# A change to a kernel

A Trainium2 kernel in raw Bass. Each change is traced through the code before it is run; then its result is given, and at the end why.

## The inputs

From the reference program:

~~~python
kernel_name = 'mk_adj_preln_d1_adj_r2_1bf779'
_drawn_inputs = setup_inputs
def setup_inputs(seed: int=0):
    np.random.seed(seed)
    _w = jnp.asarray
    def _rec_inputs():
        import jax
        import jax.numpy as jnp
        _gk = jax.random.key(seed)
        x = 0.0002141 + 1 * jax.random.normal(jax.random.fold_in(_gk, 1), (128, 64, 384), jnp.float32)
        _a = jax.random.bernoulli(jax.random.fold_in(_gk, 2), 0.125, (128, 64, 64))
        _a = jnp.logical_or(_a, jnp.swapaxes(_a, -1, -2))
        _a = jnp.logical_or(_a, jnp.eye(64, dtype=bool))
        adj = _a.astype(jnp.int32)
        return (x, adj)
    x, adj = _rec_inputs()
    def _L0_gnn_setup():
        import jax, jax.numpy as jnp
        import numpy as np
        B, S, HID, DEP, DS, NTYPES = (8, 128, 384, 64, 384, 45)
        NEG = -1000000000.0
        key = jax.random.key(seed)
        ks = jax.random.split(key, 10)
        sc = lambda fan_in: 1.0 / np.sqrt(fan_in)
        return {'h': jax.random.normal(ks[0], (B, S, HID), dtype=jnp.float32), 'dep_type_matrix': jax.random.randint(ks[1], (B, S, S), 0, NTYPES), 'dep_emb_table': jax.random.normal(ks[2], (NTYPES, DEP), dtype=jnp.float32), 'W1_w': jax.random.normal(ks[3], (HID + DEP, DS), dtype=jnp.float32) * sc(HID + DEP), 'W1_b': jnp.zeros((DS,), dtype=jnp.float32), 'W2_w': jax.random.normal(ks[4], (HID + DEP, DS), dtype=jnp.float32) * sc(HID + DEP), 'W2_b': jnp.zeros((DS,), dtype=jnp.float32), 'gcn_w': jax.random.normal(ks[5], (HID, HID), dtype=jnp.float32) * sc(HID), 'gcn_b': jnp.zeros((HID,), dtype=jnp.float32), 'Wo_w': jax.random.normal(ks[6], (DS, HID), dtype=jnp.float32) * sc(DS), 'Wo_b': jnp.zeros((HID,), dtype=jnp.float32)}
    _L0_gnn_all = _L0_gnn_setup()
    _L0_gnn_in = {k: v for k, v in _L0_gnn_all.items() if k in ('dep_emb_table', 'W1_w', 'W1_b', 'W2_w', 'W2_b', 'gcn_w', 'gcn_b', 'Wo_w', 'Wo_b')}
    del _L0_gnn_all
    return {'x': x, 'adj': adj, 'L0_gnn_dep_emb_table': _L0_gnn_in['dep_emb_table'], 'L0_gnn_W1_w': _L0_gnn_in['W1_w'], 'L0_gnn_W1_b': _L0_gnn_in['W1_b'], 'L0_gnn_W2_w': _L0_gnn_in['W2_w'], 'L0_gnn_W2_b': _L0_gnn_in['W2_b'], 'L0_gnn_gcn_w': _L0_gnn_in['gcn_w'], 'L0_gnn_gcn_b': _L0_gnn_in['gcn_b'], 'L0_gnn_Wo_w': _L0_gnn_in['Wo_w'], 'L0_gnn_Wo_b': _L0_gnn_in['Wo_b']}
def setup_inputs(seed=0):
    import zlib
    import numpy as np
    out = dict(_drawn_inputs(seed))
    spreads = {'L0_gnn_W1_b': (0.0, 0.1),
     'L0_gnn_W2_b': (0.0, 0.1),
     'L0_gnn_gcn_b': (0.0, 0.1),
     'L0_gnn_Wo_b': (0.0, 0.1)}
    factors = {}
    for name, (base, spread) in spreads.items():
        noise = np.random.default_rng([zlib.crc32(name.encode()), seed]).standard_normal(out[name].shape)
        drawn = base * np.exp(spread * noise) if base else spread * noise
        out[name] = jnp.asarray(drawn.astype(out[name].dtype))
    for name, factor in factors.items():
        out[name] = (out[name] * factor).astype(out[name].dtype)
    return out
~~~

## The kernel

This version passes the check below. Parts that the changes do not touch are left out, as marked.

~~~python
import concourse.bass as bass
from concourse import mybir
from contextlib import ExitStack
def gnn_layer_program(nc, x, adj, emb, W1, b1, W2, b2, gcn_w, gcn_b, Wo, bo, out):
    f32, f16, i32 = mybir.dt.float32, mybir.dt.float16, mybir.dt.int32
    ALU, ACT, AX = mybir.AluOpType, mybir.ActivationFunctionType, mybir.AxisListType
    P = 128
    GRAPHS, S, D = x.shape
    NT, DE = emb.shape
    DC = D // P
    KT = 4
    GT = P // S
    N = KT * P
    HALF = GRAPHS // GT // 2
    NSUP = GRAPHS * S // N
# ... lines 16 to 31 left out
    x_rows = x.rearrange("(s k g) i d -> s (g i) k d", s=NSUP, k=KT, g=GT)
    out_rows = out.rearrange("(s k g) i d -> s (g i) k d", s=NSUP, k=KT, g=GT)
    adj_rows = adj.rearrange("(t g) i j -> (g i) t j", g=GT)
    ctx = ExitStack()
    with ctx:
# ... lines 37 to 77 left out
        wo_hi = sb("wo_hi", [P, DC, D], f16)
        wo_lo = sb("wo_lo", [P, DC, D], f16)
        x_all = sb("x_all", [P, NSUP, KT, D])
        adj_all = sb("adj_all", [P, NSUP * KT, S], i32)[:, :, :]
# ... lines 82 to 85 left out
        w1_raw, w2_raw, w1T = (x_all[:, NSUP - 4 + n, 0:DC, :] for n in range(3))
        w1_dep, w2_dep = (x_all[0:DE + 1, NSUP - 4 + n, DC, :] for n in range(2))
        w2T = wider(NSUP - 1)
        wo_raw = x_all[:, NSUP - 10, 0:DC, :]
# ... lines 90 to 97 left out
        first = {name: sb(f"first_{name}", [P, KT])[:, :] for name in ("gap", "sum", "var", "root", "sq")}
# ... lines 99 to 108 left out
        g_parts = sb("g_parts", [P, DC, KT * GT, 2, S], f16)
        hg_hi = sb("hg_hi", [P, KT, D], f16)
        hg_lo = sb("hg_lo", [P, KT, D], f16)
        hg_parts = sb("hg_parts", [P, KT, GT, D], f16)
# ... lines 113 to 122 left out
        attT_all = sb("attT_all", [P, KT, 2, GT, S], f16)
        attT_parts = attT_all[:, :, 0, :, :]
        attT_hi = attT_all[:, :, 1, :, :]
        z_hi = sb("z_hi", [P, DC, N], f16)
        z_lo = sb("z_lo", [P, DC, N], f16)
        norm_scratch = wider(NSUP - 7)
        QUARTER = HALF * S // 2
        type_scratch = [x_all[:, NSUP - n, :, :].rearrange("p k d -> p (k d)")[:, 0:QUARTER] for n in (9, 8, 6, 5)]
        ty_x, ty_h, ty_hT_flat, ty_misc = (x_all[:, NSUP - 8 + n, :, :].rearrange("p k d -> p (k d)")
                                           for n in range(4))
        ty_x = ty_x.rearrange("p (k d) -> p k d", k=KT)
        ty_h = ty_h.rearrange("p (k d) -> p k d", k=KT)
        ty_hT = ty_hT_flat.rearrange("p (c n) -> p c n", c=DC)
        ty_stage = ty_misc[:, 0:DC * P].rearrange("p (c n) -> p c n", c=DC)
        ty_equal = ty_misc[:, DC * P:DC * P + KT * S].rearrange("p (k j) -> p k j", k=KT)
        ty_term = ty_misc[:, DC * P + KT * S:DC * P + 2 * KT * S].rearrange("p (k j) -> p k j", k=KT)
        ty_types = ty_misc[:, DC * P + 2 * KT * S:DC * P + 3 * KT * S].bitcast(i32)\
                   .rearrange("p (k j) -> p k j", k=KT)
        ty_emb = sb("ty_emb", [NT, DE])
        ty_embT = sb("ty_embT", [DE + 1, NT])
        ty_pT = sb("ty_pT", [P, DC, NT])
        ty_qT = sb("ty_qT", [P, DC, NT])
        ty_pqT = sb("ty_pqT", [P, DC, NT])
        ty_vec = x_all[:, NSUP - 9, 0, 0:2 * DC * NT].rearrange("p (v c n) -> p v c n", v=2, c=DC)
        ty_pq = sb("ty_pq", [P, NT])
        ty_value = sb("ty_value", [P, NT])
        ty_row = x_all[:, NSUP - 9, 1, 0:KT * NT].rearrange("p (k n) -> p k n", k=KT)
        ty_stats6 = sb("ty_stats6", [P, KT, 6])
# ... lines 151 to 157 stand in the diff
        WARM_UP = 10
        EARLY_WIDE = 2
        SPREAD, BOUND = 64, 2 * DC
        HALF_TILES = 2
        NORM_ROWS, NORM_WIDE = slice(0, 2 * P), slice(2 * P, 2 * P + 2)
        score_bank = bank[6][:, :].rearrange("p (k g j) -> p k g j", k=KT, g=GT)
        attT_bank = bank[7][:, :].bitcast(f16)[:, 0:N].rearrange("p (k g i) -> p k g i", k=KT, g=GT)
        scores = bank[7][:, N // 2:N].rearrange("p (k j) -> p k j", k=KT)
        early_bank = [[bank[b][:, :].rearrange("p (k t) -> p k t", k=KT) for b in banks] for banks in EARLY_BANK]
        g_bank = [bank[b][:, :].rearrange("p (q i) -> p q i", i=S) for b in G_BANK]
        pq_bank, pair_bank = (bank[b][:, :].rearrange("p (n w) -> p n w", w=SPREAD) for b in (6, 7))
        names = """score_copied summed masked hg_moved attT_copied attT_cleared ident16_made weighted
            att_high att_spread_made att_cleared attT_landed w1_loaded w2_loaded dep_loaded gcn_loaded wo_loaded bo_loaded adj_loaded
            adj_rest_loaded gcn_b_loaded x_loaded ident_zeroed e_one e_loaded ident_made ones_made
            w_transposed w_copied w2_copied pq_projected q_copied m_done norm_made
            x1_loaded top_step third_token bound_ready bound_wide norm_rows norms_top norms_wide type_sums type_row type_step wo_scale_ready scale_step weight_scales_ready
            m_scale_ready m_high m_split gw_high gw_split gw_vector wo_high wo_split
            types_known early_t early_high early_low coef_step pairs_done pairs_copied pair_bias_made consts_made bias_made stats_ready coef_ready h_ready h_split
            hT_landed g_done g_copied g_high g_split hg_done hg_high hg_split s_done scored
            maxed exp_bias_ready exp_done inverted att_ready attT_done attT_high z_done z_copied z_high
            z_split o_done o_added x_biased stored ty_emb_loaded ty_pe_setup ty_dve_setup ty_free ty_loaded
            ty_stats_ready ty_coef_ready ty_h_ready ty_t_done ty_hT_ready ty_rows_done ty_rows_ready
            ty_staged ty_column_done ty_dve_step ty_equal_done ty_term_done ty_added ty_base_made row_ready""".split()
        sems = {n: sem(n) for n in names}
        (score_copied, summed, masked, hg_moved, attT_copied, attT_cleared, ident16_made, weighted,
         att_high, att_spread_made, att_cleared, attT_landed, w1_loaded, w2_loaded, dep_loaded, gcn_loaded, wo_loaded, bo_loaded, adj_loaded,
         adj_rest_loaded, gcn_b_loaded, x_loaded, ident_zeroed, e_one, e_loaded, ident_made,
         ones_made, w_transposed, w_copied, w2_copied, pq_projected, q_copied, m_done, norm_made,
# ... lines 186 to 188 left out
         hT_landed, g_done, g_copied, g_high, g_split, hg_done, hg_high, hg_split, s_done,
         scored, maxed, exp_bias_ready, exp_done, inverted, att_ready, attT_done, attT_high, z_done, z_copied,
         z_high, z_split, o_done, o_added, x_biased, stored, ty_emb_loaded, ty_pe_setup, ty_dve_setup, ty_free,
         ty_loaded, ty_stats_ready, ty_coef_ready, ty_h_ready, ty_t_done, ty_hT_ready, ty_rows_done,
         ty_rows_ready, ty_staged, ty_column_done, ty_dve_step, ty_equal_done, ty_term_done, ty_added,
         ty_base_made, row_ready) = [sems[n] for n in names]
        block = ctx.enter_context(nc.Block())
        LAST = NSUP - 1
        SC_M, SC_WO, SC_GCN = 0, 1, 2
        WO_NORM, GCN_NORM = 0, 1
        MOVES = 16 * 2 * GT
        def hg_banks(s):
            return FIRST_HG_BANK if isinstance(s, int) and s == 0 else HG_BANK
        def normal_terms(s):
            return (third_mul, third_add) if isinstance(s, int) and s == 2 else (ln_mul, ln_add)
# ... lines 204 to 207 left out
        def _(sp):
# ... lines 209 to 218 left out
            def transpose_attention(s):
                sp.wait_ge(att_ready, s + 1)
                sp.wait_ge(att_spread_made, GT * s)
                sp.wait_ge(att_cleared, 1)
                sp.wait_ge(z_done, DC * s)
# ... lines 224 to 226 left out
            def move_hg(s):
                sp.wait_ge(hg_split, KT * (s + 1))
                if not isinstance(s, int) or s >= 1:
                    sp.wait_ge(z_done, DC * s)
                for g in range(GT):
# ... lines 232 to 234 left out
            def move_last_hg():
                def move_part(lanes, part, tiles):
                    for g in range(GT):
                        sp.dma_start(hg_parts[lanes, tiles, g, :], part[g * S:(g + 1) * S, tiles, :])                          .then_inc(hg_moved, 16)
                sp.wait_ge(z_done, DC * LAST)
# ... lines 240 to 257 left out
            with typed(sp):
                sp.dma_start(ty_emb[:, :], emb).then_inc(ty_emb_loaded, 16)
                with sp.Fori(0, NSUP) as s:
# ... lines 261 to 263 left out
                sp.wait_ge(ty_free, NSUP + 1)
# ... lines 265 to 282 left out
        def _(pool):
# ... lines 284 to 326 left out
            def main_coefficients(s):
                pool.wait_ge(stats_ready, s + 1)
                if isinstance(s, int) and s <= 3:
# ... lines 330 to 334 left out
                coefficients(s, third_stats6 if isinstance(s, int) and s == 2 else stats6, *normal_terms(s), coef_ready)
# ... lines 336 to 359 left out
            with typed(pool):
                pool.wait_ge(coef_ready, COEF_STEPS * 3)
                with pool.Fori(0, NSUP) as s:
                    pool.wait_ge(ty_stats_ready, s + 1)
                    coefficients(s, ty_stats6, ty_ln_mul, ty_ln_add, ty_coef_ready)
                pool.wait_ge(ty_free, NSUP + 1)
# ... lines 366 to 391 left out
        def _(act):
# ... lines 393 to 433 left out
                piece = adj_all.rearrange("p t j -> p (t j)")[:, n * QUARTER:(n + 1) * QUARTER]
                nc.scalar.activation(type_scratch[n], piece, ACT.Relu, bias=const_all[:, 0, 0:1], scale=0.5 / EDGE,
                                     accum_out=type_sum[:, n:n + 1]).then_inc(type_sums, 1)
            def wo_high_part(c):
                act.wait_ge(wo_scale_ready, 1)
                nc.scalar.activation(wo_hi[:, c, :], wo_raw[:, c, :], ACT.Copy,
                                     scale=scale[:, SC_WO:SC_WO + 1]).then_inc(wo_high, 1)
            def gcn_norm():
                act.wait_ge(gcn_loaded, 16)
                act.wait_ge(gcn_b_loaded, 16)
                nc.scalar.activation(norm_scratch, gcn_raw[:, :, :], ACT.Abs,
                                     accum_out=norm_part[:, GCN_NORM:GCN_NORM + 1]).then_inc(norm_made, 1)
            def wo_norm():
                act.wait_ge(wo_loaded, 16)
                act.wait_ge(norm_made, 1)
                nc.scalar.activation(norm_scratch[:, :, 0:D], wo_raw[:, :, :], ACT.Abs,
                                     accum_out=norm_part[:, WO_NORM:WO_NORM + 1]).then_inc(norm_made, 1)
            def m_high_part(d):
                act.wait_ge(m_done, d + 1)
                act.wait_ge(m_scale_ready, 1)
                nc.scalar.activation(m_hi[:, d, :], bank[d][:, 0:D], ACT.Copy,
                                     scale=scale[:, SC_M:SC_M + 1]).then_inc(m_high, 1)
            def g_high_part(s, c):
                act.wait_ge(g_done, DC * s + c + 1)
                if c == 0 and (not isinstance(s, int) or s >= 1):
                    act.wait_ge(s_done, s)
                nc.scalar.activation(g_parts[:, c, :, 0, :], g_bank[c], ACT.Identity,
                                     bias=pair_bias[:, c:c + 1], scale=PROJ).then_inc(g_high, 1)
            def g_whole(c):
                nc.scalar.activation(g_bank[c], g_bank[c], ACT.Identity,
                                     bias=pair_bias[:, c:c + 1], scale=PROJ).then_inc(g_copied, 1)
            def z_parts(s, c, z_bank):
                act.wait_ge(z_done, DC * s + c + 1)
                if c == 0 and (not isinstance(s, int) or s >= 1):
                    act.wait_ge(o_done, KT * s)
                nc.scalar.activation(z_hi[:, c, :], z_bank, ACT.Relu,
                                     bias=gcn_bias[:, c:c + 1], scale=Z_DOWN).then_inc(z_high, 1)
                nc.scalar.activation(z_bank, z_bank, ACT.Relu,
                                     bias=gcn_bias[:, c:c + 1], scale=Z_DOWN).then_inc(z_copied, 1)
            def hg_high_part(s, k):
                act.wait_ge(hg_done, KT * s + k + 1)
                nc.scalar.activation(hg_hi[:, k, :], bank[hg_banks(s)[k]][:, 0:D], ACT.Copy,
                                     scale=PROJ).then_inc(hg_high, 1)
            for c in range(DC):
                act.wait_ge(w_transposed, c + 1)
                nc.scalar.activation(w1T[:, c, :], bank[c][:, 0:D], ACT.Copy).then_inc(w_copied, 1)
            gcn_norm()
            wo_norm()
            m_high_part(0)
            early_normalise(0, range(EARLY_WIDE, KT))
            m_high_part(1)
            early_high_part(0, 0)
            m_high_part(2)
            early_high_part(0, 1)
            early_high_part(0, 2)
            act.wait_ge(consts_made, 1)
            types_above(0)
            types_above(1)
            for c in range(DC):
                gcn_high_part(c)
            nc.scalar.activation(gw_hi[:, :, D], pair_vec[:, 1, :], ACT.Copy,
                                 scale=scale[:, SC_M:SC_M + 1]).then_inc(gw_high, 1)
            act.wait_ge(pair_bias_made, 1)
            g_high_part(0, 0)
            g_whole(0)
            g_high_part(0, 1)
            g_whole(1)
            types_above(2)
# ... lines 502 to 504 left out
            hg_high_part(0, 0)
            early_normalise(1, range(0, EARLY_WIDE))
            hg_high_part(0, 1)
            hg_high_part(0, 2)
            hg_high_part(0, 3)
            with typed(act):
                with act.Fori(0, NSUP) as s:
# ... lines 512 to 516 left out
                act.wait_ge(ty_free, NSUP + 1)
            def attention_out(n):
                act.wait_ge(attT_done, n)
                if n == 2:
                    act.wait_ge(z_done, DC * LAST)
                nc.scalar.activation(attT_parts[:, :, :, :], attT_bank[:, :, :, :],
                                     ACT.Copy).then_inc(attT_copied, 1)
            def move_scores(s, pairs=range(GT)):
                if pairs[0] == 0:
                    act.wait_ge(s_done, s + 1)
                for g in pairs:
                    if g:
                        act.wait_ge(summed, GT * s + g)
                    to, at = slice(g * S, (g + 1) * S), slice((1 - g) * S, (2 - g) * S)
                    nc.scalar.activation(score_moved[to, :, :], score_bank[at, :, g, :],
                                         ACT.Copy).then_inc(score_copied, 1)
            def exponentials(s):
                act.wait_ge(exp_bias_ready, s + 1)
                for k in range(KT):
                    nc.scalar.activation(scores[:, k, :], scores[:, k, :], ACT.Exp,
                                         bias=exp_bias[:, k:k + 1], scale=exp_scale[:, 0:1],
                                         accum_out=row_sum[:, k:k + 1]).then_inc(exp_done, 1)
            def aggregated(s):
                last = isinstance(s, int) and s == LAST
                for c in range(DC):
                    z_parts(s - 1, c, bank[Z_BANK[c]][:, :])
                    if c == 0:
                        act.wait_ge(z_done, DC * s)
                    if c == 2 and last:
                        act.wait_ge(row_ready, KT * s + DC)
                    hg_high_part(s, c)
# ... lines 548 to 559 stand in the diff
                g_high_part(1, 1)
                g_whole(1)
                exponentials(0)
                g_high_part(1, 2)
                g_whole(2)
# ... lines 565 to 578 stand in the diff
                for c in range(DC):
                    g_high_part(s, c)
                    g_whole(c)
                aggregated(s)
                move_scores(s)
                if isinstance(s, int) and s == LAST:
                    act.wait_ge(row_ready, KT * NSUP)
                    hg_high_part(s, DC)
                if nxt2:
                    normalise(s + 2, range(0, 2))
                exponentials(s)
                if nxt2:
                    normalise(s + 2, range(2, KT))
            second_round()
            with act.Fori(2, LAST - 1) as s:
                iteration(s)
            iteration(LAST - 1, nxt2=False)
            iteration(LAST, nxt2=False)
            attention_out(2)
            for c in range(DC):
                z_parts(LAST, c, bank[LAST_Z_BANK[c]][:, :])
        @block.vector
        def _(dve):
            def statistics(s):
                early = isinstance(s, int) and s < 2
                dve.wait_ge(x1_loaded if early and s == 1 else x_loaded, 16 if early else 16 * s)
                third = isinstance(s, int) and s == 2
                if not isinstance(s, int) or s > 3:
# ... lines 607 to 630 left out
            def first_coefficients():
                mean_e, mean_o, m2_e, m2_o = (stats6[:, :, n] for n in (1, 4, 2, 5))
                gap, total, var, root, sq = (first[n] for n in ("gap", "sum", "var", "root", "sq"))
# ... lines 634 to 703 left out
            def hg_low_part(s, k):
                dve.wait_ge(hg_high, KT * s + k + 1)
                if not isinstance(s, int) or s >= 1:
                    dve.wait_ge(hg_moved, MOVES * s)
                nc.vector.scalar_tensor_tensor(hg_lo[:, k, :], bank[hg_banks(s)[k]][:, 0:D], PROJ,
                                               hg_hi[:, k, :], ALU.mult, ALU.subtract).then_inc(hg_split, 1)
# ... lines 710 to 782 left out
            def rows_and_low(s, k):
                dve.wait_ge(hg_high, KT * s + k + 1)
                row_of(s, k)
                hg_low_part(s, k)
            def row_of(s, k):
                nc.vector.tensor_scalar(row_term[:, k:k + 1], bank[hg_banks(s)[k]][:, D:D + 1], Y_SCALE,
                                        pq_scaled[:, 0:1], ALU.mult, ALU.add).then_inc(row_ready, 1)
            def wo_low_part(c):
                dve.wait_ge(wo_high, c + 1)
                low_part(wo_lo[:, c, :], wo_raw[:, c, :], wo_hi[:, c, :], SC_WO).then_inc(wo_split, 1)
# ... lines 793 to 802 left out
            for k in range(KT):
                rows_and_low(0, k)
            with typed(dve):
# ... lines 806 to 836 left out
                with dve.Fori(0, NSUP) as s:
# ... lines 838 to 854 left out
                    with dve.Fori(TYPED.start, TYPED.stop) as t:
# ... lines 856 to 864 left out
                        for g in range(GT):
# ... lines 866 to 871 left out
                        dve.wait_ge(ty_term_done, GT * KT * (n + 1))
# ... lines 873 to 875 left out
            def attention_high(n):
                dve.wait_ge(attT_copied, n)
                if n == 1:
                    dve.wait_ge(attT_cleared, 1)
                else:
                    dve.wait_ge(z_done, DC * LAST)
                for g in range(GT):
                    nc.vector.tensor_copy(attT_hi[g * S:(g + 1) * S, :, g, :],
                                          attT_bank[0:S, :, g, :]).then_inc(attT_high, 1)
            def z_low_part(s, c, z_bank):
                dve.wait_ge(z_copied, DC * s + c + 1)
                nc.vector.tensor_tensor(z_lo[:, c, :], z_bank, z_hi[:, c, :],
                                        ALU.subtract).then_inc(z_split, 1)
            def add_output(s, tiles):
                dve.wait_ge(x_biased, s + 1)
                for k in tiles:
                    dve.wait_ge(o_done, KT * s + k + 1)
                    nc.vector.scalar_tensor_tensor(x_all[:, s, k, :], bank[O_BANK[k]][:, 0:D],
                                                   out_scale[:, 0:1], x_all[:, s, k, :],
                                                   ALU.mult, ALU.add).then_inc(o_added, 1)
            def all_masks(s):
                dve.wait_ge(row_ready, KT * (s + 1))
                for k in range(KT):
                    nc.vector.tensor_scalar(masks[:, k, :], bias_all[:, KT * s + k, :], row_term[:, k:k + 1],
                                            None, ALU.add).then_inc(masked, 1)
            def last_masks():
                dve.wait_ge(row_ready, KT * LAST + DC)
                for k in range(DC):
                    nc.vector.tensor_scalar(masks[:, k, :], bias_all[:, KT * LAST + k, :], row_term[:, k:k + 1],
                                            None, ALU.add).then_inc(masked, 1)
                nc.vector.tensor_copy(masks[:, DC, :], bias_all[:, KT * LAST + DC, :]).then_inc(masked, 1)
            def last_row():
                dve.wait_ge(hg_done, KT * NSUP)
                row_of(LAST, DC)
                dve.wait_ge(row_ready, KT * NSUP)
                dve.wait_ge(scored, LAST + 1)
                nc.vector.tensor_scalar(scores[:, DC, :], scores[:, DC, :], row_term[:, DC:DC + 1], None,
                                        ALU.add).then_inc(scored, 1)
# ... lines 914 to 919 stand in the diff
                    if g:
                        dve.wait_ge(score_copied, GT * s + g)
# ... lines 922 to 927 stand in the diff
                                        ALU.add).then_inc(scored, 1)
                if last:
                    last_row()
                dve.wait_ge(scored, s + 2 if last else s + 1)
                nc.vector.tensor_reduce(row_max[:, :], scores[:, :, :], AX.X, ALU.max).then_inc(maxed, 1)
                dve.wait_ge(maxed, s + 1)
                nc.vector.tensor_scalar(exp_bias[:, :], row_max[:, :], exp_nscale[:, 0:1], None,
                                        ALU.mult).then_inc(exp_bias_ready, 1)
            def attention(s):
                dve.wait_ge(exp_done, KT * (s + 1))
                nc.vector.reciprocal(row_inv[:, :], row_sum[:, :]).then_inc(inverted, 1)
                dve.wait_ge(inverted, s + 1)
                nc.vector.tensor_tensor(scores[:, :, :], scores[:, :, :],
                                        row_inv[:, :].unsqueeze(2).broadcast_to([P, KT, S]),
                                        ALU.mult).then_inc(weighted, 1)
                dve.wait_ge(weighted, s + 1)
                if isinstance(s, int) and s == 1:
                    dve.wait_ge(attT_done, 1)
                    dve.wait_ge(att_cleared, 1)
                elif not isinstance(s, int) or s > 1:
                    dve.wait_ge(attT_landed, 16 * (s - 1))
                nc.vector.tensor_scalar(att_parts[:, :, 0, :], scores[:, :, :], A_SCALE, None,
                                        ALU.mult).then_inc(att_high, 1)
                if not isinstance(s, int) or 1 <= s < LAST:
                    for g in range(GT):
                        rows = slice(g * S, (g + 1) * S)
                        nc.vector.tensor_scalar(att_spread[rows, :, g, :], scores[rows, :, :], A_SCALE, None,
                                                ALU.mult).then_inc(att_spread_made, 1)
                dve.wait_ge(att_high, s + 1)
                nc.vector.scalar_tensor_tensor(att_parts[:, :, 1, :], scores[:, :, :], A_SCALE,
                                               att_parts[:, :, 0, :], ALU.mult, ALU.subtract)\
                  .then_inc(att_ready, 1)
            def second_round():
                for c in range(DC):
                    early_low_part(1, c)
                dve.wait_ge(bias_made, 1)
                masked_scores(0)
                g_low_part(1, 0)
                g_low_part(1, 1)
                wo_low_part(0)
                attention(0)
# ... lines 969 to 984 stand in the diff
                        last_aggregated()
                        return
                    z_low_part(s - 1, c, bank[Z_BANK[c]][:, :])
                    rows_and_low(s, c)
                rows_and_low(s, DC)
                scored_and_added(s)
            def scored_and_added(s):
                masked_scores(s)
                add_output(s - 1, range(2))
                attention(s)
                add_output(s - 1, range(2, KT))
            def last_aggregated():
                dve.wait_ge(hg_done, KT * LAST + DC)
                row_of(LAST, 2)
                last_masks()
                z_low_part(LAST - 1, 2, bank[Z_BANK[2]][:, :])
                masked_scores(LAST, last=True)
                hg_low_part(LAST, 2)
                hg_low_part(LAST, DC)
                add_output(LAST - 1, range(1))
                attention(LAST)
                add_output(LAST - 1, range(1, 2))
            def iteration(s, nxt2=True):
                g_low_part(s, 0)
                g_low_part(s, 1)
                g_low_part(s, 2)
                if nxt2:
                    statistics(s + 2)
# ... lines 1013 to 1019 left out
            add_output(LAST - 1, range(2, KT))
            for c in range(DC):
                z_low_part(LAST, c, bank[LAST_Z_BANK[c]][:, :])
            add_output(LAST, range(KT))
        @block.tensor
        def _(pe):
# ... lines 1026 to 1035 left out
            def hg_read(tiles):
                pe.wait_ge(hg_split, tiles)
# ... lines 1038 to 1050 left out
            def early_transposes(s):
                pe.wait_ge(h_ready, 2 * KT * (s + 1))
                for c in range(DC):
                    if s and c < 2:
                        pe.wait_ge(g_split, c + 2)
                    elif s:
                        hg_read(1)
# ... lines 1058 to 1112 left out
            def scores_of(s, half):
                for k in range(KT):
                    for g in range(GT):
                        cols = slice(g * S, (g + 1) * S)
                        for d in range(DC):
                            nc.tensor.matmul(score_bank[:, k, g, :], g_parts[:, d, GT * k + g, :, :],
                                             hT_parts[half][:, k, 0, d, cols], start=(k == 0 and g == 0 and d == 0),
                                             stop=(d == DC - 1), skip_group_check=True)
                for k in range(KT):
                    for d in range(DC):
                        for g in range(GT):
                            rows = slice(g * S, (g + 1) * S)
                            last = nc.tensor.matmul(score_bank[rows, k, g, :], g_parts[:, d, GT * k + g, 0, :],
# ... lines 1126 to 1128 left out
            def g_chunk(c, half, before=None):
                split_product(bank[G_BANK[c]][:, :],
                              lambda d: (m_hi[:, d, c * P:(c + 1) * P], m_lo[:, d, c * P:(c + 1) * P]),
                              lambda d: (hT_parts[half][:, :, 0, d, :], hT_parts[half][:, :, 1, d, :]), before).then_inc(g_done, 1)
            def chunk_ready(s):
                def wait(d):
                    if isinstance(s, int) and s < 2:
# ... lines 1136 to 1145 left out
            def hg_tile(s, k, half, before=None):
                split_product(bank[hg_banks(s)[k]][:, 0:D + 1],
                              lambda d: (hT_parts[half][:, k, 0, d, :], hT_parts[half][:, k, 1, d, :]),
                              lambda d: (gw_hi[:, d, :], gw_lo[:, d, :]), before).then_inc(hg_done, 1)
# ... lines 1150 to 1158 left out
            with typed(pe):
                hg_read(KT)
# ... lines 1161 to 1177 left out
                                            start=(c == 0), stop=(c == DC - 1))
                last.then_inc(ty_pe_setup, 1)
                pe.wait_ge(ty_free, 1)
                with pe.Fori(0, NSUP) as s:
                    pe.wait_ge(ty_h_ready, s + 1)
                    for c in range(DC):
                        for k in range(KT):
                            last = nc.tensor.transpose(bank[4 + c][:, k * P:(k + 1) * P],
                                                       ty_h[:, k, c * P:(c + 1) * P], ident[:, :])
                    last.then_inc(ty_t_done, 1)
                    pe.wait_ge(ty_hT_ready, s + 1)
                    for k in range(KT):
                        for c in range(DC):
                            last = nc.tensor.matmul(bank[7][:, k * NT:(k + 1) * NT], ty_hT[:, c, k * P:(k + 1) * P],
                                                    ty_vec[:, 1, c, :], start=(c == 0), stop=(c == DC - 1))
                    last.then_inc(ty_rows_done, 1)
                    with pe.Fori(TYPED.start, TYPED.stop) as t:
                        pe.wait_ge(ty_staged, len(TYPED) * s + t - TYPED.start + 1)
                        for c in range(DC):
                            last = nc.tensor.matmul(bank[4][:, :], ty_stage[:, c, :], ty_hT[:, c, :],
                                                    start=(c == 0), stop=(c == DC - 1))
                        last.then_inc(ty_column_done, 1)
                pe.wait_ge(ty_free, NSUP + 1)
            early_transposes(1)
            pe.wait_ge(g_split, DC)
            scores_of(0, 0)
            def transposed_attention(s):
                pe.wait_ge(att_ready, s)
# ... lines 1206 to 1211 stand in the diff
                    last = nc.tensor.transpose(attT_bank[:, k, :, :], att_parts[:, k, :, :], ident16[:, :])
                last.then_inc(attT_done, 1)
            def free_hg_tile(s, k, half):
# ... lines 1215 to 1221 stand in the diff
                    pe.wait_ge(attT_high, GT)
                    pe.wait_ge(attT_copied, 1)
                else:
                    pe.wait_ge(attT_landed, 16 * (s - 1))
                hg_read(KT * s)
                pe.wait_ge(hg_moved, MOVES * s)
                for c in range(DC):
                    if not isinstance(s, int) or 2 <= s <= LAST:
                        pe.wait_ge(o_added, KT * (s - 2) + c + 1)
                    for k in range(KT):
                        cols = slice(c * P, (c + 1) * P)
                        nc.tensor.matmul(bank[z_bank[c]][:, k * P:(k + 1) * P], hg_hi[:, k, cols],
                                         attT_hi[:, k, :, :], start=True, stop=False)
                        for g in range(GT):
                            at = k * P + g * S
                            last = nc.tensor.matmul(bank[z_bank[c]][:, at:at + S], hg_parts[:, k, g, cols],
                                                    attT_parts[:, k, g, :], start=False, stop=(g == GT - 1))
                    last.then_inc(z_done, 1)
            def last_aggregation():
                pe.wait_ge(attT_copied, 2)
                hg_read(KT * NSUP)
                pe.wait_ge(score_copied, GT * NSUP)
                pe.wait_ge(summed, GT * NSUP)
                pe.wait_ge(hg_moved, MOVES * LAST + 16 * 3 * GT)
                for c in range(DC):
                    for k in range(KT):
                        for g in range(GT):
                            at = k * P + g * S
                            nc.tensor.matmul(bank[LAST_Z_BANK[c]][:, at:at + S], hg_parts[:, k, g, c * P:(c + 1) * P],
                                             attT_parts[:, k, g, :], start=(k == 0 and g == 0), stop=False,
                                             skip_group_check=True)
                    pe.wait_ge(attT_high, GT * 2)
                    for k in range(KT):
                        last = nc.tensor.matmul(bank[LAST_Z_BANK[c]][:, k * P:(k + 1) * P],
# ... lines 1256 to 1263 stand in the diff
                        transposed_attention(LAST + 1)
                    if k == DC:
# ... lines 1266 to 1272 stand in the diff
                pe.wait_ge(summed, GT * s)
                scores_of(s, half)
            def second_round():
                for c in range(DC):
                    g_chunk(c, 1, chunk_ready(1) if c == 0 else None)
                free_hg_tile(1, 0, 1)
                free_hg_tile(1, 1, 1)
                transposed_attention(1)
                free_hg_tile(1, 2, 1)
                aggregation(1, Z_BANK)
                scored_supertile(1, 1)
                free_hg_tile(1, 3, 1)
                pe.wait_ge(wo_split, DC)
                output(1)
            def iteration(s, half):
                for c in range(DC):
                    if c == 0:
                        hg_read(KT * s)
                    if c == DC - 1:
                        pe.wait_ge(o_added, KT * (s - 1))
                    g_chunk(c, half, chunk_ready(s) if c == 0 else None)
                last = isinstance(s, int) and s == LAST
                for k in range(KT):
                    if last and k == DC:
                        scored_supertile(s, half)
                    free_hg_tile(s, k, half)
                    if k == 0:
                        aggregation(s, Z_BANK)
# ... lines 1301 to 1303 left out
            def last_output():
                for e in range(DC):
                    pe.wait_ge(z_high, DC * LAST + e + 1)
                    for k in range(KT):
# ... lines 1308 to 1310 left out
                        nc.tensor.matmul(bank[O_BANK[k]][:, 0:D], z_rows, wo_hi[:, e, :],
                                         start=(e == 0), stop=False)
                        nc.tensor.matmul(bank[O_BANK[k]][:, 0:D], z_rows, wo_lo[:, e, :], start=False, stop=False)
                pe.wait_ge(z_split, DC * (LAST + 1))
                for k in range(KT):
                    for e in range(DC):
                        last = nc.tensor.matmul(bank[O_BANK[k]][:, 0:D], z_lo[:, e, k * P:(k + 1) * P],
                                                wo_hi[:, e, :], start=False, stop=(e == DC - 1))
                    last.then_inc(o_done, 1)
# ... lines 1320 to 1345 left out
~~~

## The check

Each version is built for the chip and then run in the instruction-level simulator with its race detector on. The run must end, and the outputs must be finite and agree with the reference within bounds. A version can fail by a data race, a semaphore race, a deadlock, NaN or inf, wrong values, a read of memory that it has not written, or a refusal by the build. The simulator fills memory that was never written with NaN and refuses most reads of bytes that still belong to an earlier tile. The race detector takes semaphore waits and drains, with what follows from them, as order. Queue order serves between TensorE's matmuls and transposes, except in the row-tile case below; on another engine it does not order a compute instruction's write after an earlier compute instruction's read, whatever the distance. It also counts as data races, when nothing orders them, two engines on one PSUM bank and 32-partition quadrant, reads included; two matmuls from different row tiles of one tiling mode into one bank and quadrant; and two Pool instructions in which different Q7 cores both read or both write the same 16 partitions, the cores being counted from each operand's start partition. A wait on an engine's compute instruction covers its earlier compute instructions. Most reads of SBUF or PSUM bytes last written under another tensor's name are refused, padding included.

## Change 1, to the kernel above

~~~diff
--- before.py
+++ after.py
@@ -151,7 +151,7 @@
         ty_ln_mul = sb("ty_ln_mul", [P, KT])[:, :]
         ty_ln_add = sb("ty_ln_add", [P, KT])[:, :]
         bank = [ctx.enter_context(nc.psum_tensor(f"bank{i}", [P, 512], f32)) for i in range(8)]
-        G_BANK, Z_BANK, HG_BANK, O_BANK = (0, 1, 2), (3, 4, 5), (0, 1, 2, 0), (3, 4, 5, 2)
+        G_BANK, Z_BANK, HG_BANK, O_BANK = (0, 1, 2), (3, 4, 5), (0, 1, 2, 7), (3, 4, 5, 2)
         LAST_Z_BANK = (0, 1, 6)
         EARLY_BANK = ((3, 4, 5), (1, 2, 3))
         FIRST_HG_BANK = (3, 4, 5, 7)
@@ -548,12 +548,11 @@
                 if not last:
                     hg_high_part(s, DC)
             def second_round():
-                wo_high_part(0)
                 for c in range(DC):
                     early_high_part(1, c)
                 move_scores(0, range(1))
-                wo_high_part(1)
-                wo_high_part(2)
+                for c in range(DC):
+                    wo_high_part(c)
                 g_high_part(1, 0)
                 move_scores(0, range(1, GT))
                 g_whole(0)
@@ -565,14 +564,13 @@
                 third_tokens(range(0, HALF_TILES))
                 attention_out(1)
                 third_tokens(range(HALF_TILES, KT))
-                z_parts(0, 0, bank[Z_BANK[0]][:, :])
-                act.wait_ge(z_done, DC)
-                hg_high_part(1, 0)
-                z_parts(0, 1, bank[Z_BANK[1]][:, :])
-                z_parts(0, 2, bank[Z_BANK[2]][:, :])
-                for k in range(1, KT):
+                for c in range(DC):
+                    z_parts(0, c, bank[Z_BANK[c]][:, :])
+                move_scores(1, range(1))
+                for k in range(KT):
+                    act.wait_ge(row_ready, KT + k + 1)
                     hg_high_part(1, k)
-                move_scores(1)
+                move_scores(1, range(1, GT))
                 exponentials(1)
                 normalise(3)
             def iteration(s, nxt2=True):
@@ -914,6 +912,9 @@
             def masked_scores(s, last=False):
                 if not last:
                     all_masks(s)
+                summed_scores(s)
+                score_maxima(s, last)
+            def summed_scores(s):
                 dve.wait_ge(s_done, s + 1)
                 dve.wait_ge(masked, KT * (s + 1))
                 for g in range(GT):
@@ -922,6 +923,7 @@
                     rows = slice(g * S, (g + 1) * S)
                     nc.vector.tensor_tensor(scores[rows, :, :], score_bank[rows, :, g, :], masks[rows, :, :],
                                             ALU.add).then_inc(summed, 1)
+            def score_maxima(s, last=False):
                 dve.wait_ge(summed, GT * (s + 1))
                 dve.wait_ge(score_copied, GT * (s + 1))
                 nc.vector.tensor_tensor(scores[:, :, :], scores[:, :, :], score_moved[:, :, :],
@@ -969,16 +971,24 @@
                 g_low_part(1, 2)
                 wo_low_part(1)
                 attention_high(1)
+                wo_low_part(2)
                 part_statistics(3, range(KT))
-                z_low_part(0, 0, bank[Z_BANK[0]][:, :])
-                rows_and_low(1, 0)
-                z_low_part(0, 1, bank[Z_BANK[1]][:, :])
-                wo_low_part(2)
-                z_low_part(0, 2, bank[Z_BANK[2]][:, :])
-                for k in range(1, KT):
-                    rows_and_low(1, k)
+                for c in range(DC):
+                    z_low_part(0, c, bank[Z_BANK[c]][:, :])
+                    dve.wait_ge(hg_done, KT + c + 1)
+                    row_of(1, c)
+                dve.wait_ge(hg_done, KT * 2)
+                row_of(1, DC)
                 dve.wait_ge(bias_made, 2)
-                scored_and_added(1)
+                all_masks(1)
+                summed_scores(1)
+                for k in range(DC):
+                    hg_low_part(1, k)
+                score_maxima(1)
+                hg_low_part(1, DC)
+                add_output(0, range(2))
+                attention(1)
+                add_output(0, range(2, KT))
             def aggregated(s):
                 for c in range(DC):
                     if c == 2 and isinstance(s, int) and s == LAST:
@@ -1206,6 +1216,7 @@
                 if s == 1:
                     pe.wait_ge(ident16_made, 1)
                 else:
+                    hg_read(KT * NSUP)
                     pe.wait_ge(attT_high, GT)
                     pe.wait_ge(attT_copied, 1)
                 for k in range(KT):
@@ -1215,7 +1226,9 @@
                 if k < DC:
                     pe.wait_ge(g_split, DC * s + k + 1)
                 else:
-                    hg_read(KT * s + 1)
+                    hg_read(KT * s)
+                    pe.wait_ge(attT_high, GT)
+                    pe.wait_ge(attT_copied, 1)
                 hg_tile(s, k, half)
             def aggregation(s, z_bank):
                 if isinstance(s, int) and s == 1:
@@ -1256,8 +1269,12 @@
                                                 hg_hi[:, k, c * P:(c + 1) * P], attT_hi[:, k, :, :], start=False,
                                                 stop=True, skip_group_check=True)
                     last.then_inc(z_done, 1)
+            def z_ready(c):
+                pe.wait_ge(z_split, c + 1)
             def output(s):
-                pe.wait_ge(z_split, DC * s)
+                first = isinstance(s, int) and s == 1
+                if not first:
+                    pe.wait_ge(z_split, DC * s)
                 for k in range(KT):
                     rows = slice(k * P, (k + 1) * P)
                     if k == DC and isinstance(s, int) and s == LAST:
@@ -1266,7 +1283,8 @@
                         hg_read(KT * s + DC)
                     split_product(bank[O_BANK[k]][:, 0:D],
                                   lambda e: (z_hi[:, e, rows], z_lo[:, e, rows]),
-                                  lambda e: (wo_hi[:, e, :], wo_lo[:, e, :])).then_inc(o_done, 1)
+                                  lambda e: (wo_hi[:, e, :], wo_lo[:, e, :]),
+                                  z_ready if first and k == 0 else None).then_inc(o_done, 1)
             def scored_supertile(s, half):
                 pe.wait_ge(g_split, DC * (s + 1))
                 pe.wait_ge(score_copied, GT * s)
~~~

### Trace

1. Diff, in order.
- `HG_BANK` fourth entry 0 → 7: heads tile 3 of every supertile s >= 1 now lands in `bank[7][:, 0:D + 1]`.
- ACT `second_round`: the three `wo_high_part` calls are grouped after `move_scores(0, range(1))`; the z parts form one loop; `move_scores(1, range(1))` moves before the `hg_high_part(1, k)` loop, which gains `row_ready` waits. The explicit `z_done, DC` wait goes.
- DVE: `masked_scores` splits into `summed_scores` and `score_maxima`.
- DVE `second_round`: `wo_low_part(2)` moves up; row_of(1, 0..3) run before the masks; `hg_low_part(1, 0..2)` go between the sums and the maxima, `hg_low_part(1, DC)` after the maxima.
- PE `transposed_attention`: else arm gains `hg_read(KT * NSUP)`.
- PE `free_hg_tile`: k == DC arm waits `hg_read(KT * s)`, `attT_high` >= 2, `attT_copied` >= 1.
- PE `output`: for s == 1 the `z_split` wait becomes per chunk through `z_ready`.

2. Constants: P = 128, S = 64, D = 384, DC = 3, KT = 4, GT = 2, N = 512, NSUP = 16, LAST = 15. `attT_bank` is bank 7 as fp16 elements 0..511, so fp32 columns 0..255. `scores = bank[7][:, N // 2:N]` takes fp32 columns 256..511. `score_bank` is bank 6. A heads tile writes columns 0..384. In bank 7 it therefore overlaps all of `attT_bank` and columns 256..384 of `scores`. Two questions follow: who orders the tile with the attT users, and who orders it with the `scores` users?

3. ACT wo parts. `wo_low_part(0)` waits `wo_high` 1, and that increment now comes after `move_scores(0, range(1))`. That move needs only `s_done` 1, which PE gives in `scores_of(0, 0)` before its own `second_round`. DVE's earlier `masked_scores(0)` needs `score_copied` 1 for g = 1 and `score_copied` 2 for the maximum. ACT gives the second in `move_scores(0, range(1, GT))` after `g_high_part(1, 0)`, which needs `summed` 1 and `g_done` 4. No cycle appears there.

4. z loop on ACT. `z_parts(0, c)` waits `z_done` c + 1, so after c = 2 the count 3 has been met. The removed `act.wait_ge(z_done, DC)` is covered by that. It protects `hg_hi`, read by aggregation(1), against `hg_high_part(1, 0)`.

5. Deadlock question for supertile 1. ACT `move_scores(1, range(1))` needs `s_done` 2. PE issues tiles 0, 1, 2, aggregation(1), then `scored_supertile(1, 1)`, with waits `g_split` 6, `score_copied` 2, `summed` 2; all are met by work earlier on ACT and DVE. Next, `free_hg_tile(1, 3, 1)` needs `hg_split` 4, made by `rows_and_low(0, k)`, and the attT counts, already met at aggregation(1). So `hg_done` reaches 8 without any supertile 1 heads part being read.
DVE needs `z_copied` 1..3 and `hg_done` 5..8, all available, so `row_ready` reaches 8. ACT's waits 5..8 close. `output(1)` at k = 3 writes bank 2 after `hg_read(7)`; `hg_low_part(1, 2)` supplies it once `summed_scores(1)` has passed `score_copied` 3, given by ACT's early move. No hang is found.

6. `z_ready` in `output(1)`. The first pass waits `z_split` 1, 2, 3 as it reaches chunks; `split_product`'s body is left out, so when the callback fires is not shown. Bank 3 is first written after `z_split` 1, whose `z_low_part(0, 0)` was the last reader of Z bank 3. Its predecessors on ACT are covered through `z_copied`. Tile k = 1 in bank 4 follows the chunk waits in queue order. Provided the callback fires per e, this closes.

7. Bank 7 against attT in supertile 1. `attT_bank` is read by `attention_out(1)` and `attention_high(1)`. The new waits `attT_copied` >= 1 and `attT_high` >= 2 cover both. The `scores` of supertile 0 were last read by `attention(0)`; its `att_ready` 1 is waited by `transposed_attention(1)` ahead of the tile. So the tile's write itself is ordered.

8. What follows the tile in bank 7? The readers of heads tile (1, 3) are `row_of(1, DC)`, column 384, then ACT's `hg_high_part(1, 3)`, columns 0..383, and DVE's `hg_low_part(1, DC)`, the same columns.
DVE order is `row_of(1, DC)`, `all_masks(1)`, `summed_scores(1)`. The last waits `s_done` 2 and `masked` 8, and for g = 1 `score_copied` 3, then writes `nc.vector.tensor_tensor(scores[rows, :, :], ...)` into bank 7, columns 256..511.

9. Is that write ordered after ACT's read of bank 7? `masked` 8 comes from `row_ready` 8, which comes from `hg_done` 8. None of these depends on `hg_high`. `score_copied` 3 is issued by ACT before the `hg_high_part(1, k)` loop, so it says nothing about them. The first `hg_high` wait on DVE is in `hg_low_part(1, 0)`, after both sums.
In the other direction, `hg_high_part(1, 3)` waits only `row_ready` 8 and `hg_done` 8; neither covers the sums. The `summed` 3 wait comes later, in `move_scores(1, range(1, GT))`. So ACT reads bank 7 columns 0..383 on all partitions while DVE may write columns 256..511. These are the same bytes at 256..383, and the same bank and quadrants. The Trainium skill's PSUM page says that two different engines on one bank and quadrant together collide, disjoint columns included. Nothing closes this.

10. The values are hurt too: `hg_low_part(1, DC)` runs after `summed_scores` and `score_maxima`, so columns 256..383 of its source already hold scores. That is certain on every order.

11. Middle supertile, s = 5. PE tile (5, 3) follows aggregation(5), which waits `attT_landed` 64; SP's `transpose_attention` waits `att_ready`, so supertile 4's `scores` are spent. On DVE, `rows_and_low(5, DC)` waits `hg_high` 24 before `masked_scores(5)`. The middle trips close.

12. Last, s = 15. PE issues `scored_supertile(15)` before tile 3, now into bank 7. DVE `last_aggregated` uses `last_masks` with `row_ready` 63, then sums into `scores` without waiting for `hg_done` 64. The tile waits `hg_split` 60 and old attT counts only, so PE and DVE both write bank 7 with no order. A second conflict stands here, and the tile would erase part of the scores.

13. Forecast. First met is supertile 1: ACT's `hg_high_part(1, 3)` read of bank 7 against DVE's `summed_scores(1)` write, unordered in the printed waits. The supertile 15 conflict and the wrong low part come later. No hang precedes them, so a data race is expected.

Verdict before the run: it fails with a data race (chance of passing: 3 in 100).

### Result

The version failed with a data race.

~~~text
PsumBankConflict: PSUM bank conflict (core 0): DVE WRITE(bank7) and the earlier Activation READ(bank7) both use PSUM bank 7, partitions 0-31, and nothing orders them: the earlier instruction is Activation instruction #74 and engine DVE is only synchronized with Activation instructions through #69.
Prior Instruction I-912 : ACT Activation wait:S[hg_done]>=8 out=[dt.float16@hg_hi_set+1152:[[1536, 128], [1, 384]]] in=[dt.float32@bank7_set:[[512, 128], [1, 384]], 0, 0.000003814697265625, 0] func=ActivationFunctionType.Copy  update:S[hg_high]++1
Current Instruction I-1600 : DVE TensorTensor wait:S[masked]>=8 out=[dt.float32@bank7_set+256:[[512, 64], [1, 256]]] in=[dt.float32@bank6_set:[[512, 64], [128, 4], [1, 64]], dt.float32@masks_set:[[256, 64], [1, 256]]] op=AluOpType.add  update:S[summed]++1
~~~

## Trying a fix

Step 9 found this: Activation #74 (I-912, `hg_done` >= 8) is `hg_high_part(1, 3)`; I-1600 is `summed_scores(1)`, g = 0, synchronized only through #69. Steps 10 and 12 share the bank choice. Returning tile 3 to bank 0 cures all three; `hg_low_part(1, 0)` must then precede `row_of(1, DC)`.

~~~diff
--- before.py
+++ after.py
@@ -152,5 +152,5 @@
         ty_ln_add = sb("ty_ln_add", [P, KT])[:, :]
         bank = [ctx.enter_context(nc.psum_tensor(f"bank{i}", [P, 512], f32)) for i in range(8)]
-        G_BANK, Z_BANK, HG_BANK, O_BANK = (0, 1, 2), (3, 4, 5), (0, 1, 2, 7), (3, 4, 5, 2)
+        G_BANK, Z_BANK, HG_BANK, O_BANK = (0, 1, 2), (3, 4, 5), (0, 1, 2, 0), (3, 4, 5, 2)
         LAST_Z_BANK = (0, 1, 6)
         EARLY_BANK = ((3, 4, 5), (1, 2, 3))
@@ -978,4 +978,5 @@
                     dve.wait_ge(hg_done, KT + c + 1)
                     row_of(1, c)
+                hg_low_part(1, 0)
                 dve.wait_ge(hg_done, KT * 2)
                 row_of(1, DC)
@@ -983,5 +984,5 @@
                 all_masks(1)
                 summed_scores(1)
-                for k in range(DC):
+                for k in range(1, DC):
                     hg_low_part(1, k)
                 score_maxima(1)
@@ -1227,7 +1228,5 @@
                     pe.wait_ge(g_split, DC * s + k + 1)
                 else:
-                    hg_read(KT * s)
-                    pe.wait_ge(attT_high, GT)
-                    pe.wait_ge(attT_copied, 1)
+                    hg_read(KT * s + 1)
                 hg_tile(s, k, half)
             def aggregation(s, z_bank):
~~~

Tile (1, 3) waits `hg_split` 5, so bank 0 has been read by both engines. That count needs `hg_high` 5, whose move needs only `s_done` 2, issued before the tile; hence no cycle. Bank 7 then holds no heads tile after supertile 0, and supertile 15 regains its former order. The remaining risk is the left-out `split_product`, which likely calls `z_ready` per chunk, or another fault of the reordered second round. A pass is likely. Chance of passing: 85 in 100.

The patched version passed the check.

The run confirms that the patched order passes in the simulator; it was not run on a chip. The patch cures the fault by taking back the bank move and its waits for every supertile from 1 on; the rest of the reordered second round stays. PE's tile (1, 3) waits `hg_split` 5 again, as before the change, instead of 4, so one low part precedes the sums. The hunks were not tested singly. The added `hg_read(KT * NSUP)` in `transposed_attention` is redundant, as it already was in change 1: `att_ready` 16 comes after `hg_low_part(LAST, DC)` on DVE.

## Why change 1 failed

The deciding rule, on the Trainium skill's PSUM page and in the message: two engines on one bank and quadrant must be ordered, reads included. A count that follows only from a tile's producer says nothing of its other readers.

Before the change tile 3 of supertile 1 sat in bank 0, apart from `scores`, and `rows_and_low(1, k)` took `hg_high` up to 8 before the masks. On a chip the two accesses collide if they meet in time, and the source of `hg_low_part(1, DC)` is spoilt whatever the timing (not run).

The trace in hindsight. Step 9 decided it, and the message names exactly its pair. Step 10's spoilt low part and step 12's supertile 15 conflict (tile 3 waits `hg_split` 60, the sums wait `s_done` 16 and `masked` 64) follow from printed lines but were not run. The patched version has neither, since its tile 3 is in bank 0. Step 6 rested on the left-out body of `split_product`; the failing result does not settle when `z_ready` fires, but the patched version keeps those lines and passed in the simulator.

To carry over. When a tile moves to a PSUM bank that another buffer shares, list the tile's write and every reader of it, and check that each is ordered with every access of another engine to that bank and quadrant. A wait on the tile's producer does not by itself cover the tile's readers. Where the columns overlap, the other buffer's next write must also come after the tile's last read.
